# A change to a kernel

A Trainium2 kernel in raw Bass for eight cores. Each change is traced through the code before it is run; then its result is given, and at the end why.

## The inputs

From the reference program:

~~~python
kernel_name = 'mk_recurrent_d1_jaxref_1024_3e0338'
def setup_inputs(seed: int = 0):
    np.random.seed(seed)
    _w = jnp.asarray
    def _L0_attn_setup():
        import jax, jax.numpy as jnp
        import numpy as np
        B, S, D = (8, 2048, 1024)
        key = jax.random.key(seed)
        k1, k2, k3, k4 = jax.random.split(key, 4)
        return {'hidden_states': jax.random.normal(k1, (B, S, D), dtype=jnp.float32), 'w_dec_attn': jax.random.normal(k2, (D, D), dtype=jnp.float32), 'w_out': jax.random.normal(k3, (D, 2 * D), dtype=jnp.float32) * 0.02, 'b_out': jnp.zeros((D,), dtype=jnp.float32)}
    _L0_attn_in = _L0_attn_setup()
    def _L0_ffn_setup():
        import jax, jax.numpy as jnp
        import numpy as np
        HIDDEN = 1024
        INTER = 4096
        N_EXPERTS = 8
        TOP_K = 2
        INIT_STD = 0.02
        key = jax.random.key(seed)
        ks = jax.random.split(key, 6)
        x = jax.random.normal(ks[0], (2, 1024, HIDDEN), dtype=jnp.float32)
        Wg = jax.random.normal(ks[1], (N_EXPERTS, HIDDEN), dtype=jnp.float32) * INIT_STD
        W1 = jax.random.normal(ks[2], (N_EXPERTS, HIDDEN, INTER), dtype=jnp.float32) * INIT_STD
        b1 = jnp.zeros((N_EXPERTS, INTER), dtype=jnp.float32)
        W2 = jax.random.normal(ks[3], (N_EXPERTS, INTER, HIDDEN), dtype=jnp.float32) * INIT_STD
        b2 = jnp.zeros((N_EXPERTS, HIDDEN), dtype=jnp.float32)
        return {'x': x, 'Wg': Wg, 'W1': W1, 'b1': b1, 'W2': W2, 'b2': b2}
    _L0_ffn_in = _L0_ffn_setup()
    _d = {
        "L0_attn_hidden_states": _L0_attn_in["hidden_states"],
        "L0_attn_w_dec_attn": _L0_attn_in["w_dec_attn"],
        "L0_attn_w_out": _L0_attn_in["w_out"],
        "L0_attn_b_out": _L0_attn_in["b_out"],
        "L0_ffn_Wg": _L0_ffn_in["Wg"],
        "L0_ffn_W1": _L0_ffn_in["W1"],
        "L0_ffn_b1": _L0_ffn_in["b1"],
        "L0_ffn_W2": _L0_ffn_in["W2"],
        "L0_ffn_b2": _L0_ffn_in["b2"],
    }
    _x0 = _d["L0_attn_hidden_states"]
    _d["L0_attn_hidden_states"] = jax.random.normal(jax.random.fold_in(jax.random.key(seed), 1), (2, 8192, 1024), dtype=_x0.dtype)
    del _x0
    return _d
~~~

## The kernel

This version passes the check below. Parts that the changes do not touch are left out, as marked.

~~~python
from contextlib import ExitStack
import numpy as np
import ml_dtypes
import concourse.bass as bass
import concourse.mybir as mybir
from concourse.bass_utils import run_bass_kernel_spmd
F32 = mybir.dt.float32
BF16 = mybir.dt.bfloat16
I32 = mybir.dt.int32
U8 = mybir.dt.uint8
AF = mybir.ActivationFunctionType
ALU = mybir.AluOpType
AX = mybir.AxisListType
D = 1024
NE = 8
S = 8192
TQ = 2048
NQT = 16
NEG = -3.0e38
KB = 1024
NB = 24
WID = [128 if b % 3 == 1 else 256 for b in range(NB)]
TILE0 = [sum(WID[:b]) // 128 for b in range(NB + 1)]
NTILE = TILE0[NB]
NSLOT = NTILE * 128
NPC = 32
NWROW = NE * 16 * 128
UNITS = [(c2, qt) for c2 in range(8) for qt in range(2 * c2, NQT)]
NU = len(UNITS)
PAIR_U0 = [min(u for u in range(NU) if UNITS[u][0] == c) for c in range(8)] + [NU]
def n_chunks(u):
    c2, qt = UNITS[u]
    return 1 if qt == 2 * c2 else 2
# ... lines 34 to 52 stand in the diff
    d_w1, d_w2 = din("W1r", [NWROW + 128, 2048]), din("W2r", [NWROW + 128, 2048])
    d_b1, d_b2 = din("b1T", [128, 256]), din("b2", [NE, D])
    d_idb = din("ident_bf", [128, 128], BF16)
    d_cb = din("cnst_bf", [128, 256], BF16)
# ... lines 57 to 64 stand in the diff
            return e(nc.semaphore(name))
        rA = e(nc.sbuf_tensor("rA", [128, 32 * KB], U8))
        rB = e(nc.sbuf_tensor("rB", [128, 32 * KB], U8))
        rC = e(nc.sbuf_tensor("rC", [128, 64 * KB], U8))
        rD = e(nc.sbuf_tensor("rD", [128, 64 * KB], U8))
        idb = e(nc.sbuf_tensor("idb", [128, 128], BF16))
        cb = e(nc.sbuf_tensor("cb", [128, 256], BF16))
        cf = e(nc.sbuf_tensor("cf", [128, 64], F32))
# ... lines 73 to 79 left out
        pbuf = e(nc.sbuf_tensor("pbuf", [128, 2 * 1024], BF16))
# ... lines 81 to 84 left out
        widx = e(nc.sbuf_tensor("widx", [128, NB * 16], I32))
# ... lines 86 to 91 stand in the diff
        q_fm = part(rB, 0, 32 * KB, BF16)
        ctx = part(rC, 0, 64 * KB, F32)
# ... lines 94 to 136 stand in the diff
        psK = e(nc.psum_tensor("psK", [128, 1024], BF16))
        TK = [psT, psK]
# ... lines 139 to 151 stand in the diff
        t_s, t_p, t_pv = sem("t_s"), sem("t_p"), sem("t_pv")
# ... lines 153 to 160 stand in the diff
        a_e, a_p, a_h, a_ta, a_si = sem("a_e"), sem("a_p"), sem("a_h"), sem("a_ta"), sem("a_si")
        block = e(nc.Block())
        @block.sync
        def _(sp):
# ... lines 165 to 223 stand in the diff
                    sp.dma_start(out=d_ctx[qt * 128:(qt + 1) * 128, :], in_=cnb[:, :]).then_inc(o_ctx, 16)
            def load_f(qt):
                sl = qt % 4
                sp.dma_start(out=f_xT[sl], in_=d_xT[:, qt * 1024:(qt + 1) * 1024]).then_inc(l_f[sl], 16)
                sp.dma_start(out=f_ctx[sl], in_=d_ctx[qt * 128:(qt + 1) * 128, :]).then_inc(l_f[sl], 16)
            def load_fx(qt):
                sp.dma_start(out=f_x[qt % 4], in_=d_xq[qt * 128:(qt + 1) * 128, :]).then_inc(l_fx[qt % 4], 16)
            for b in range(NB):
                if b + 2 < NB:
                    load_xg(b + 2)
# ... lines 234 to 241 stand in the diff
                        load_fx(qt)
                for n in range(TILE0[b], TILE0[b + 1]):
                    sp.wait_ge(v_o, n + 1)
                    sp.dma_start(out=d_os[n * 128:(n + 1) * 128, :], in_=ost[n % 4]).then_inc(o_os[n % 4], 16)
            for qt in range(NQT):
# ... lines 247 to 253 left out
                sp.wait_ge(v_out, qt + 1)
                sp.dma_start(out=d_y[qt * 128:(qt + 1) * 128, :], in_=f_x[sl]).then_inc(o_y[sl], 16)
            for sl in range(4):
                sp.wait_ge(o_y[sl], 16 * 4)
        @block.gpsimd
        def _(g):
            last_slot, last_w = g.to_reg(NSLOT - 1), g.to_reg(NWROW - 1)
            g.dma_start(out=wgT[:, :], in_=d_wg).then_inc(l_wg, 16)
# ... lines 262 to 267 stand in the diff
                for sl in (slot1, slot2):
                    g.indirect_dma_start(
                        out=d_xs, out_offset=bass.IndirectOffsetOnAxis(ap=sl[:, tt:tt + 1], axis=0),
                        in_=xn_tm[:, tt * 1024:(tt + 1) * 1024], in_offset=None,
                        bounds_check=last_slot).then_inc(o_sc, 16)
# ... lines 273 to 279 stand in the diff
                    out=ring[k], out_offset=None, in_=d_w1 if k < 16 else d_w2,
                    in_offset=bass.IndirectOffsetOnAxis(ap=widx[:, j:j + 1], axis=0),
                    bounds_check=last_w, oob_is_err=False).then_inc(l_w[k], 16)
# ... lines 283 to 298 stand in the diff
                        fetch(b + 1, k)
                    if b:
                        g.wait_ge(t_w, (b - 1) * 16 + k + 1)
# ... lines 302 to 311 stand in the diff
            for qt in range(NQT):
# ... lines 313 to 319 left out
        @block.tensor
# ... lines 321 to 335 stand in the diff
            t.wait_ge(l_c, 2 * 16)
            for i in range(4):
                turn(i)
            t.wait_ge(l_wdec, 8 * 16)
            for n in range(32):
                ts, fcp = divmod(n, 8)
                if fcp == 0:
                    t.wait_ge(v_xT, 4 * ts + 4)
# ... lines 344 to 353 left out
                elif n < 16:
                    if n == 12:
                        t.wait_ge(l_wg, 16)
                    for qt in range(4 * (n - 12), 4 * (n - 12) + 4):
                        t.wait_ge(v_xT, qt + 1)
                        for fc in range(8):
                            x = t.matmul(psX[:, qt * 8:(qt + 1) * 8],
# ... lines 361 to 394 stand in the diff
                t.wait_ge(a_e, u + 1)
# ... lines 396 to 401 left out
            def pv(u):
                c2, qt = UNITS[u]
                nk = 4 * n_chunks(u)
                t.wait_ge(a_p, u + 1)
# ... lines 406 to 417 stand in the diff
            scores(0, 0)
# ... lines 419 to 433 left out
            def first(b, ich):
# ... lines 435 to 440 left out
                if m >= 2:
# ... lines 442 to 447 stand in the diff
                                 xg[b % 2][:, fc * wid:(fc + 1) * wid], start=(fc == 0), stop=(fc == 7))
                x.then_inc(t_h, 1)
            def second(b, ich):
# ... lines 451 to 453 left out
                t.wait_ge(a_h, b * 32 + ich + 1)
# ... lines 455 to 468 left out
                if ich % 2 == 1:
                    x.then_inc(t_w, 1)
            for ich in range(32):
# ... lines 472 to 477 stand in the diff
                        second(b, i - 2)
            def turn_c(qt):
                sl = qt % 2
                t.wait_ge(l_f[qt % 4], 32 * (qt // 4 + 1))
# ... lines 482 to 488 stand in the diff
                x.then_inc(t_cT, 1)
# ... lines 490 to 496 stand in the diff
                if qt >= 2:
# ... lines 498 to 521 left out
        def _(v):
            steps = [0]
            def step(inst):
                inst.then_inc(v_step, 1)
                steps[0] += 1
                v.wait_ge(v_step, steps[0])
            def stat(i):
                so = (i % 4) * 16
                sl, turn = xs_at(i)
                v.wait_ge(l_x[sl], 16 * turn)
                if i >= 4:
                    v.wait_ge(a_xn, i - 3)
                step(v.bn_stats(stats[:, so:so + 6], xst[xs_at(i)[0]][:, 0:512]))
                step(v.bn_stats(stats[:, so + 6:so + 12], xst[xs_at(i)[0]][:, 512:1024]))
                step(v.bn_aggr(stats[:, so + 12:so + 14], stats[:, so:so + 12]))
# ... lines 537 to 561 stand in the diff
                return a.rearrange("p (t e) -> p t e", e=8)
            def by_t(a):
                return a.unsqueeze(2).to_broadcast([128, 16, 8])
            L, eq, oh1, oh2, L2, pos, cnt, incl, base = (arr(k) for k in range(9))
            oh = rt[:, 256:512].rearrange("p (t e) -> p t e", e=8)
            col = rt[:, 1280:1536]
            m1, r1, m2, r2, d12, ex = (col[:, k * 16:(k + 1) * 16] for k in range(6))
            slots, n_t, n_p, odd = col[:, 96:128], col[:, 128:136], col[:, 136:144], col[:, 144:152]
            over, over_to, ebf2 = col[:, 152:160], col[:, 184:192], col[:, 160:184]
            wide = rt[:, 1536:1920]
            last, over2, free, nth = wide[:, 0:8], wide[:, 8:16], wide[:, 16:56], wide[:, 56:96]
# ... lines 573 to 582 stand in the diff
            step(v.tensor_copy(L, psX[:, 0:128]))
# ... lines 584 to 590 left out
            step(v.scalar_tensor_tensor(L2, oh1, -1.0e30, L, ALU.mult, ALU.add))
# ... lines 592 to 604 stand in the diff
            step(v.tensor_tensor_scan(incl, rst, cnt, 0.0, ALU.mult, ALU.add))
            step(v.tensor_tensor(base, incl, cnt, ALU.subtract))
# ... lines 607 to 612 stand in the diff
                return a.unsqueeze(2).to_broadcast([128, n, m])
            def cols_of(a, n, m):
                return a.unsqueeze(1).to_broadcast([128, n, m])
# ... lines 616 to 658 left out
            step(v.tensor_tensor(tmp, place, tile, ALU.subtract))
# ... lines 660 to 692 stand in the diff
                sc = psS[:, (u % 2) * 1024:(u % 2) * 1024 + 512 * n_chunks(u)]
                v.wait_ge(t_s, u + 1)
# ... lines 695 to 701 left out
                else:
                    v.scalar_tensor_tensor(nm[:, k:k + 1], mx, -1.0, nm[:, k - 1:k], ALU.mult, ALU.min).then_inc(v_nm, 1)
            def rescale(u):
                c2, qt = UNITS[u]
                k = qt * 8 + c2
# ... lines 707 to 716 stand in the diff
                if is_last(u):
# ... lines 718 to 725 left out
                    v.tensor_scalar_mul(cnb[:, :], c_t, lsum[:, 8:9]).then_inc(v_cn, 1)
            v.wait_ge(l_k, 4 * 16)
            softmax(0)
            for u in range(NU):
                new = key_tiles(u - 1) if u else []
                for i in new[0:1]:
# ... lines 732 to 737 stand in the diff
                    stat(i)
# ... lines 739 to 741 left out
            def b1_of(b):
# ... lines 743 to 748 left out
                v.reduce_sum(b1s[:, (b % 3) * 32:(b % 3 + 1) * 32], b1tmp.rearrange("p (i e) -> p i e", e=8),
                             axis=AX.X).then_inc(v_b1, 1)
# ... lines 751 to 755 left out
            for b in range(NB):
                if b + 2 < NB:
                    b1_of(b + 2)
                for k in range(WID[b] // 128):
# ... lines 760 to 762 left out
                    else:
# ... lines 764 to 777 stand in the diff
                sl, sf = qt % 2, qt % 4
# ... lines 779 to 794 left out
        def _(s):
            steps = [0]
            def step(inst):
                inst.then_inc(a_step, 1)
                steps[0] += 1
                s.wait_ge(a_step, steps[0])
            def norm(i):
                so = (i % 4) * 16
                var, neg, nb = stats[:, so + 13:so + 14], stats[:, so + 12:so + 13], stats[:, so + 14:so + 15]
                s.wait_ge(v_var, i + 1)
                step(s.activation(var, var, AF.Ln, bias=eps))
                step(s.activation(var, var, AF.Exp, scale=-0.5))
                step(s.activation(nb, neg, AF.Identity, scale=var))
# ... lines 808 to 834 stand in the diff
# ... lines 835 to 849 left out
            for u in range(NU):
# ... lines 851 to 853 left out
                for i in key_tiles(u):
                    norm(i)
# ... lines 856 to 862 stand in the diff
                    s.wait_ge(t_w, (b - 1) * 16)
                for ich in range(32):
                    s.wait_ge(t_h, b * 32 + ich + 1)
                    s.activation(h_sb[b % 2][:, ich * WID[b]:(ich + 1) * WID[b]], HB[ich % 2][:, 0:WID[b]], AF.Gelu,
                                 bias=b1s[:, (b % 3) * 32 + ich:(b % 3) * 32 + ich + 1]).then_inc(a_h, 1)
            s.wait_ge(t_w, NB * 16)
# ... lines 869 to 877 left out
def _host_inputs(inputs):
    def arr(name):
        return np.ascontiguousarray(np.asarray(inputs[name]), dtype=np.float32)
# ... lines 881 to 886 left out
    cf = np.zeros((128, 496), dtype=np.float32)
# ... lines 888 to 918 left out
# ... lines 919 to 929 stand in the diff
# ... lines 930 to 942 left out
~~~

## The check

Each version is built for the chip and then run in the instruction-level simulator with its race detector on. The run must end, and the outputs must be finite and agree with the reference within bounds. A version can fail by a data race, a semaphore race, a deadlock, NaN or inf, wrong values, a read of memory that it has not written, or a refusal by the build. The simulator fills memory that was never written with NaN and refuses most reads of bytes that still belong to an earlier tile.

## Change 1, to the kernel above

~~~diff
--- before.py
+++ after.py
@@ -34,19 +34,31 @@
 def is_last(u):
     c2, qt = UNITS[u]
     return qt // 2 == c2
+def _plan():
+    order, unit = [(c, j) for c in range(2) for j in (1, 2, 3)], [-1] * 6
+    of7 = [(c, j) for c in (14, 15) for j in (1, 2, 3)]
+    for p in range(7):
+        u0, n = PAIR_U0[p], 16 - 2 * p
+        if p < 6:
+            order += [(c, j) for c in (2 * p + 2, 2 * p + 3) for j in (1, 2, 3)]
+            unit += [u0 + i * (n - 2) // 6 for i in range(6)]
+        if p >= 4:
+            order += of7[2 * (p - 4):2 * (p - 4) + 2]
+            unit += [u0 + (n - 2 if p < 6 else 0) + i for i in range(2)]
+    return order, unit
+ORDER, BEGIN = _plan()
+NFIRST = NQT + 6
+NXT = NQT + len(ORDER)
+READY = [NQT + 1 + max(i for i, (c, _) in enumerate(ORDER) if c // 2 == p) for p in range(8)]
 def key_tiles(u):
-    c2, qt = UNITS[u]
-    if c2 == 7:
-        return []
-    nun = 16 - 2 * c2
-    return [16 + (c2 + 1) * 8 + i for i in range(8) if i * (nun - 2) // 8 == u - PAIR_U0[c2]]
+    return [NQT + i for i, at in enumerate(BEGIN) if at == u]
 def build_nc():
     nc = bass.Bass("TRN2", target_bir_lowering=False)
     def din(name, shape, dt=F32):
         return nc.dram_tensor(name, shape, dt, kind="ExternalInput").ap()
     def scratch(name, shape, dt=BF16):
         return nc.dram_tensor(name, shape, dt, kind="Internal").ap()
-    d_xq, d_xk = din("xq", [TQ, D]), din("xk", [S, D])
+    d_xq, d_xk = din("xq", [TQ, D]), din("xk", [S - TQ, D])
     d_mask = din("masks", [2, 128, 512], BF16)
     d_wdec, d_wout = din("w_dec", [8, 128, D]), din("w_out", [16, 128, D])
     d_bout, d_wg = din("b_out", [1, D]), din("WgT", [128, 64])
@@ -57,8 +69,8 @@
     d_cf = din("cnst_f", [128, 496])
     d_y = nc.dram_tensor("y", [TQ, D], F32, kind="ExternalOutput").ap()
     d_xs, d_os = scratch("x_sorted", [NSLOT, D]), scratch("o_sorted", [NSLOT, D])
-    d_xT, d_ctx = scratch("xT_own", [128, NQT * D]), scratch("ctx_own", [TQ, D])
-    d_gT = scratch("gates_T", [NE, TQ])
+    d_xT, d_xn = scratch("xT_own", [128, NQT * D]), scratch("xn_own", [128, NQT * D])
+    d_ctx = scratch("ctx_own", [TQ, D])
     with ExitStack() as stack:
         e = stack.enter_context
         def sem(name):
@@ -86,6 +98,7 @@
         zero = cnb
         gw = e(nc.sbuf_tensor("gw", [128, 32], F32))
         b1s = e(nc.sbuf_tensor("b1s", [128, 96], F32))
+        gate_b = e(nc.sbuf_tensor("gate_b", [128, 128], BF16))
         def part(r, lo, size, dt):
             return r[:, lo:lo + size].bitcast(dt)
         xT = part(rA, 0, 32 * KB, BF16)
@@ -94,43 +107,47 @@
         wdec = part(rC, 16 * KB, 16 * KB, BF16)
         xn_tm = part(rC, 32 * KB, 32 * KB, BF16)
         h_sb = [part(rC, 0, 16 * KB, BF16), part(rB, 0, 16 * KB, BF16)]
-        wout = [part(rC, i * 2 * KB, 2 * KB, BF16) for i in range(8)]
-        wout += [part(rB, (16 + i * 2) * KB, 2 * KB, BF16) for i in range(8)]
-        xg = [part(rA, 12 * KB, 4 * KB, BF16), part(rC, 16 * KB, 4 * KB, BF16)]
+        wout = [part(rB, (16 + i * 2) * KB, 2 * KB, BF16) for i in range(8)]
+        wout += [part(rC, i * 2 * KB, 2 * KB, BF16) for i in range(8)]
+        xg = [part(rA, 12 * KB, 4 * KB, BF16), part(rC, 44 * KB, 4 * KB, BF16)]
         ost = [part(rC, 20 * KB + i * 2 * KB, 2 * KB, BF16) for i in range(4)]
-        kfm = [part(rD, i * 16 * KB, 8 * KB, BF16) for i in range(4)]
-        ktm = [part(rD, i * 16 * KB + 8 * KB, 8 * KB, BF16) for i in range(4)]
-        rt = part(rD, 32 * KB, 8 * KB, F32)
-        gT_st = part(rD, 56 * KB, 4 * KB, BF16)
-        xst = [part(rD, 40 * KB + i * 4 * KB, 4 * KB, F32) for i in range(4)]
+        c_at = [(rD, c % 4 * 16 * KB) for c in range(14)] + [(rC, 0), (rC, 16 * KB)]
+        kfm = [part(r, lo, 8 * KB, BF16) for r, lo in c_at]
+        ktm = [part(r, lo + 8 * KB, 8 * KB, BF16) for r, lo in c_at]
+        xst = [part(rD, (32 + i * 4) * KB, 4 * KB, F32) for i in range(4)]
+        xst += [part(rC, i * 4 * KB, 4 * KB, F32) for i in range(4)]
         xst += [part(rA, i * 4 * KB, 4 * KB, F32) for i in range(3)]
         ring = [part(rA, (16 + i * 4) * KB, 4 * KB, BF16) for i in range(4)]
-        ring += [part(rC, (28 + i * 4) * KB, 4 * KB, BF16) for i in range(5)]
-        ring += [part(rD, i * 4 * KB, 4 * KB, BF16) for i in range(16)]
+        ring += [part(rC, (32 + i * 4) * KB, 4 * KB, BF16) for i in range(3)]
+        ring += [part(rD, (32 + i * 4) * KB, 4 * KB, BF16) for i in range(8)]
+        ring += [part(rD, i * 4 * KB, 4 * KB, BF16) for i in range(8)]
+        ring += [part(rA, i * 4 * KB, 4 * KB, BF16) for i in range(3)]
+        ring += [part(rC, 16 * KB, 4 * KB, BF16), part(rC, 28 * KB, 4 * KB, BF16)]
         ring += [part(rC, (48 + i * 4) * KB, 4 * KB, BF16) for i in range(4)]
-        ring += [part(rA, i * 4 * KB, 4 * KB, BF16) for i in range(3)]
         b1all = masks[:, 0:512].bitcast(F32)
         b1tmp = pbuf[:, 512:1024].bitcast(F32)
-        f_x = [part(rD, i * 4 * KB, 4 * KB, F32) for i in range(4)]
-        f_xT = [part(rD, (16 + i * 2) * KB, 2 * KB, BF16) for i in range(4)]
-        f_ctx = [part(rA, (16 + i * 2) * KB, 2 * KB, BF16) for i in range(4)]
-        f_cT = [part(rA, (24 + i * 2) * KB, 2 * KB, BF16) for i in range(2)]
-        f_gT = part(rA, 28 * KB, 4 * KB, BF16)
-        f_y = [part(rC, (28 + i * 4) * KB, 4 * KB, F32) for i in range(2)]
-        f_th = [part(rC, (36 + i * 2) * KB, 2 * KB, BF16) for i in range(2)]
-        f_sg = [part(rC, (40 + i * 2) * KB, 2 * KB, BF16) for i in range(2)]
-        f_b2, f_bo = part(rC, 44 * KB, 2 * KB, BF16), part(rC, 46 * KB, 2 * KB, BF16)
-        f_o1 = [part(rD, (28 + i * 2) * KB, 2 * KB, BF16) for i in range(4)]
-        f_o2 = [part(rD, (36 + i * 2) * KB, 2 * KB, BF16) for i in range(4)]
+        f_x = [part(rD, (32 + i * 4) * KB, 4 * KB, F32) for i in range(4)]
+        f_xT = [part(rD, (48 + i * 2) * KB, 2 * KB, BF16) for i in range(4)]
+        f_ctx = [part(rD, (56 + i * 2) * KB, 2 * KB, BF16) for i in range(4)]
+        f_cT = [part(rA, (16 + i * 2) * KB, 2 * KB, BF16) for i in range(2)]
+        f_gT = part(rA, 20 * KB, 4 * KB, BF16)
+        f_b2, f_bo = part(rA, 24 * KB, 2 * KB, BF16), part(rA, 26 * KB, 2 * KB, BF16)
+        f_th = [part(rC, (32 + i * 2) * KB, 2 * KB, BF16) for i in range(2)]
+        f_sg = [part(rC, (36 + i * 2) * KB, 2 * KB, BF16) for i in range(2)]
+        f_y = [part(rC, (40 + i * 4) * KB, 4 * KB, F32) for i in range(2)]
+        f_o1 = [part(rD, (4 + i * 2) * KB, 2 * KB, BF16) for i in range(4)]
+        f_o2 = [part(rD, (12 + i * 2) * KB, 2 * KB, BF16) for i in range(4)]
         tri, ones = cb[:, 0:128], cb[:, 128:256]
         eps, mp1 = cf[:, 0:1], cf[:, 2:4]
         pidx, iota8, ebf = cf[:, 8:24], cf[:, 24:32], cf[:, 40:64]
-        cf_r = part(rD, 60 * KB, 432 * 4, F32)
+        rt = part(rD, 48 * KB, 8 * KB, F32)
+        cf_r = part(rD, 56 * KB, 432 * 4, F32)
+        big = part(rD, 60 * KB, 4 * KB, F32)
         rst, tie, thr1, thr2 = cf_r[:, 0:128], cf_r[:, 128:256], cf_r[:, 256:272], cf_r[:, 272:280]
         pairs_of, place40, count24 = cf_r[:, 280:312], cf_r[:, 312:352], cf_r[:, 352:376]
         own24, first8 = cf_r[:, 376:400], cf_r[:, 400:408]
         def xs_at(i):
-            return (i % 4, i // 4 + 1) if i < 24 else (4 + (i - 24) % 3, (i - 24) // 3 + 1)
+            return (i % 8, i // 8 + 1) if i < NFIRST else (8 + (i - NFIRST) % 3, (i - NFIRST) // 3 + 1)
         psS = e(nc.psum_tensor("psS", [128, 2048], F32))
         psX = e(nc.psum_tensor("psX", [128, 1024], F32))
         psT = e(nc.psum_tensor("psT", [128, 1024], BF16))
@@ -139,13 +156,14 @@
         HB = [psT[:, :].bitcast(F32), psK[:, :].bitcast(F32)]
         psO = [psS[:, 0:1024], psS[:, 1024:2048], psX[:, :]]
         l_c, l_k, l_wg, l_wdec = sem("l_c"), sem("l_k"), sem("l_wg"), sem("l_wdec")
-        l_x = [sem(f"l_x{i}") for i in range(7)]
+        l_x = [sem(f"l_x{i}") for i in range(11)]
+        l_own = [sem("l_own0"), sem("l_own1")]
         l_w = [sem(f"l_w{i}") for i in range(NPC)]
         l_xg, l_b1 = [sem("l_xg0"), sem("l_xg1")], sem("l_b1")
-        l_wo, l_fc, l_gT = sem("l_wo"), sem("l_fc"), sem("l_gT")
+        l_wo, l_fc = sem("l_wo"), sem("l_fc")
         l_f = [sem(f"l_f{i}") for i in range(4)]
         l_fx, l_o = [sem(f"l_fx{i}") for i in range(4)], [sem(f"l_o{i}") for i in range(4)]
-        o_fill, o_sc, o_sp, o_gT, o_ctx = (sem(n) for n in ("o_fill", "o_sc", "o_sp", "o_gT", "o_ctx"))
+        o_fill, o_sc, o_xT, o_xn, o_ctx = (sem(n) for n in ("o_fill", "o_sc", "o_xT", "o_xn", "o_ctx"))
         o_os = [sem(f"o_os{i}") for i in range(4)]
         o_y = [sem(f"o_y{i}") for i in range(4)]
         t_xT, t_q, t_lg, t_rt, t_gT = (sem(n) for n in ("t_xT", "t_q", "t_lg", "t_rt", "t_gT"))
@@ -153,8 +171,8 @@
         t_h, t_w, t_o = sem("t_h"), sem("t_w"), sem("t_o")
         t_cT, t_out, t_yb = sem("t_cT"), sem("t_out"), sem("t_yb")
         v_step, v_zero, v_var, v_xT = sem("v_step"), sem("v_zero"), sem("v_var"), sem("v_xT")
-        v_mask, v_gd, v_gate, v_cnt, v_gT, v_slot, v_widx = (
-            sem(n) for n in ("v_mask", "v_gd", "v_gate", "v_cnt", "v_gT", "v_slot", "v_widx"))
+        v_mask, v_gd, v_cnt, v_gT, v_slot, v_widx = (
+            sem(n) for n in ("v_mask", "v_gd", "v_cnt", "v_gT", "v_slot", "v_widx"))
         v_nm, v_cx, v_cn, v_b1 = sem("v_nm"), sem("v_cx"), sem("v_cn"), sem("v_b1")
         v_o, v_cT, v_y, v_out = sem("v_o"), sem("v_cT"), sem("v_y"), sem("v_out")
         a_step, a_xn, a_q, a_ge = sem("a_step"), sem("a_xn"), sem("a_q"), sem("a_ge")
@@ -165,59 +183,76 @@
             def load_x(i):
                 sl, turn = xs_at(i)
                 if turn > 1:
-                    sp.wait_ge(a_xn, i - 3 if i < 24 else i - 2)
-                src = d_xq[i * 128:(i + 1) * 128, :] if i < 16 else d_xk[(i - 16) * 128:(i - 15) * 128, :]
+                    sp.wait_ge(a_xn, i - 7 if i < NFIRST else i - 2)
+                src = d_xq[i * 128:(i + 1) * 128, :] if i < 16 else d_xk[(3 * ORDER[i - 16][0] + ORDER[i - 16][1] - 1) * 128:
+                                                                         (3 * ORDER[i - 16][0] + ORDER[i - 16][1]) * 128, :]
                 sp.dma_start(out=xst[sl], in_=src).then_inc(l_x[sl], 16)
             load_x(0)
             sp.dma_start(out=cf[:, :], in_=d_cf[:, 0:64]).then_inc(l_c, 16)
             sp.dma_start(out=idb[:, :], in_=d_idb).then_inc(l_c, 16)
             for i in range(1, 4):
                 load_x(i)
-            for i in range(4, 8):
+            sp.wait_ge(l_wdec, 4 * 16)
+            for i in range(4, 16):
                 load_x(i)
             sp.dma_start(out=cb[:, :], in_=d_cb).then_inc(l_k, 16)
             for i in range(2):
                 sp.dma_start(out=masks[:, i * 512:(i + 1) * 512], in_=d_mask[i]).then_inc(l_k, 16)
             sp.dma_start(out=cf_r, in_=d_cf[:, 64:496]).then_inc(l_k, 16)
-            for i in range(8, 16):
+            for i in range(16, NFIRST):
                 load_x(i)
-            sp.wait_ge(v_zero, 1)
-            nr = NSLOT // 128
-            xs3 = d_xs.rearrange("(p r) d -> p r d", p=128)
-            for i in range(6):
-                lo, hi = nr * i // 6, nr * (i + 1) // 6
-                sp.dma_start(out=xs3[:, lo:hi, :],
-                             in_=zero[:, :].unsqueeze(1).to_broadcast([128, hi - lo, 1024])).then_inc(o_fill, 16)
-            for i in range(16, 22):
+            sp.wait_ge(v_xT, 2)
+            for c in range(2):
+                sp.dma_start(out=ktm[c][:, 0:1024], in_=xn_tm[:, c * 1024:(c + 1) * 1024]).then_inc(l_own[0], 16)
+                sp.dma_start(out=kfm[c][:, 0:1024], in_=xT[:, c * 1024:(c + 1) * 1024]).then_inc(l_own[0], 16)
+            sp.wait_ge(v_xT, 8)
+            sp.dma_start(out=d_xT[:, 0:8192], in_=xT[:, 0:8192]).then_inc(o_xT, 16)
+            sp.wait_ge(t_q, 16)
+            sp.wait_ge(t_lg, 8)
+            sp.wait_ge(o_xT, 16)
+            sp.wait_ge(l_own[0], 64)
+            for i in key_tiles(0) + key_tiles(1):
                 load_x(i)
-            load_x(22)
-            load_x(23)
+            sp.wait_ge(a_xn, 16)
+            sp.dma_start(out=d_xn, in_=xn_tm).then_inc(o_xn, 16)
             sp.wait_ge(v_xT, 16)
-            sp.dma_start(out=d_xT, in_=xT).then_inc(o_sp, 16)
-            sp.wait_ge(v_gT, 1)
-            sp.dma_start(out=d_gT, in_=gT_st[0:8, :]).then_inc(o_gT, 16)
-            sp.wait_ge(t_q, 32)
-            sp.wait_ge(t_lg, 16)
-            sp.wait_ge(o_sp, 16)
+            sp.dma_start(out=d_xT[:, 8192:16384], in_=xT[:, 8192:16384]).then_inc(o_xT, 16)
+            def load_own(p):
+                for c in (2 * p, 2 * p + 1):
+                    sp.dma_start(out=ktm[c][:, 0:1024], in_=d_xn[:, c * 1024:(c + 1) * 1024]).then_inc(l_own[p % 2], 16)
+                    sp.dma_start(out=kfm[c][:, 0:1024], in_=d_xT[:, c * 1024:(c + 1) * 1024]).then_inc(l_own[p % 2], 16)
             def load_xg(b):
                 if b >= 2:
                     sp.wait_ge(t_h, 32 * (b - 1))
                 sp.dma_start_transpose(out=xg[b % 2][:, 0:8 * WID[b]].rearrange("p (c n) -> p c n", c=8),
                                        in_=d_xs[TILE0[b] * 128:TILE0[b + 1] * 128, :]).then_inc(l_xg[b % 2], 16)
             for u in range(NU):
-                if u == 0:
-                    for i in key_tiles(0) + key_tiles(1):
-                        load_x(i)
-                if u == 16:
-                    sp.wait_ge(o_sc, 32 * 16)
-                    load_xg(0)
-                    sp.dma_start(out=b1all, in_=d_b1).then_inc(l_b1, 16)
-                if u == PAIR_U0[3] + 2:
-                    sp.wait_ge(v_cn, 5)
-                    load_xg(1)
                 if u + 2 < NU:
                     for i in key_tiles(u + 2):
                         load_x(i)
+                if u == 4:
+                    sp.wait_ge(a_xn, NFIRST)
+                    sp.wait_ge(v_widx, 1)
+                    sp.wait_ge(o_xn, 16)
+                    sp.wait_ge(o_xT, 2 * 16)
+                    load_own(1)
+                for p in range(2, 7):
+                    if u == PAIR_U0[p - 1] + 1:
+                        sp.wait_ge(t_pv, PAIR_U0[p - 1])
+                        load_own(p)
+                if u == PAIR_U0[5] + 2:
+                    sp.wait_ge(v_cn, 8)
+                    sp.wait_ge(l_own[1], 3 * 64)
+                    load_own(7)
+                if u == 16:
+                    sp.wait_ge(o_sc, 32 * 16)
+                    sp.wait_ge(t_q, 32)
+                    sp.wait_ge(t_lg, 16)
+                    load_xg(0)
+                    sp.dma_start(out=b1all, in_=d_b1).then_inc(l_b1, 16)
+                if u == PAIR_U0[5] + 3:
+                    sp.wait_ge(v_cn, 12)
+                    load_xg(1)
                 if is_last(u):
                     qt = UNITS[u][1]
                     sp.wait_ge(v_cn, qt + 1)
@@ -234,8 +269,6 @@
                 if b == NB - 1:
                     sp.wait_ge(t_h, NB * 32)
                     sp.wait_ge(o_ctx, NQT * 16)
-                    sp.wait_ge(o_gT, 16)
-                    sp.dma_start(out=f_gT[0:8, :], in_=d_gT).then_inc(l_gT, 16)
                     for qt in range(4):
                         load_f(qt)
                     for qt in range(4):
@@ -262,6 +295,14 @@
             g.wait_ge(l_x[1], 16)
             for fc in range(8):
                 g.dma_start(out=wdec[:, fc * 1024:(fc + 1) * 1024], in_=d_wdec[fc]).then_inc(l_wdec, 16)
+            g.wait_ge(l_x[xs_at(NFIRST - 1)[0]], 16 * xs_at(NFIRST - 1)[1])
+            g.wait_ge(v_zero, 1)
+            nr = NSLOT // 128
+            xs3 = d_xs.rearrange("(p r) d -> p r d", p=128)
+            for i in range(6):
+                lo, hi = nr * i // 6, nr * (i + 1) // 6
+                g.dma_start(out=xs3[:, lo:hi, :],
+                            in_=zero[:, :].unsqueeze(1).to_broadcast([128, hi - lo, 1024])).then_inc(o_fill, 16)
             g.wait_ge(v_slot, 2)
             g.wait_ge(o_fill, 6 * 16)
             for tt in range(NQT):
@@ -273,7 +314,7 @@
             g.wait_ge(v_widx, 1)
             g.wait_ge(t_q, 32)
             g.wait_ge(t_lg, 16)
-            g.wait_ge(o_sp, 16)
+            g.wait_ge(o_xT, 2 * 16)
             def fetch(b, k):
                 j = b * 16 + k % 16
                 g.indirect_dma_start(
@@ -283,16 +324,22 @@
             for k in range(NPC):
                 if k == 4:
                     g.wait_ge(v_cn, 12)
-                elif k == 9:
+                elif k == 7:
+                    g.wait_ge(t_pv, PAIR_U0[6])
+                elif k == 15:
                     g.wait_ge(t_pv, PAIR_U0[7])
-                elif k == 17:
+                elif k == 23:
+                    g.wait_ge(a_xn, NXT)
+                elif k == 26:
                     g.wait_ge(t_pv, NU)
-                elif k == 25:
+                elif k == 28:
                     g.wait_ge(v_cn, NQT)
-                elif k == 29:
-                    g.wait_ge(a_xn, 80)
                 fetch(0, k)
             for b in range(NB):
+                if b == 2:
+                    g.wait_ge(t_s, NU)
+                    for fc in range(8):
+                        g.dma_start(out=wout[fc], in_=d_wout[fc]).then_inc(l_wo, 16)
                 for k in range(16):
                     if b + 1 < NB:
                         g.wait_ge(t_h, b * 32 + 2 * k + 2)
@@ -302,10 +349,10 @@
                         fetch(b, 16 + k)
             g.wait_ge(t_h, NB * 32)
             g.wait_ge(t_w, (NB - 1) * 16)
-            for fc in range(16):
-                g.dma_start(out=wout[fc], in_=d_wout[fc]).then_inc(l_wo, 16)
             g.dma_start(out=f_b2[0:8, :], in_=d_b2).then_inc(l_fc, 16)
             g.dma_start(out=f_bo[0:1, :], in_=d_bout).then_inc(l_fc, 16)
+            for fc in range(8, 16):
+                g.dma_start(out=wout[fc], in_=d_wout[fc]).then_inc(l_wo, 16)
             g.wait_ge(t_w, NB * 16)
             for i in range(4):
                 g.wait_ge(o_os[i], 16 * (NTILE // 4))
@@ -321,15 +368,18 @@
         def _(t):
             def turn(i):
                 t.wait_ge(a_xn, i + 1)
-                if 2 <= i < 24:
-                    t.wait_ge(v_xT, i - 1)
+                if i < NFIRST:
+                    bank = TK[i % 2]
+                    if i >= 2:
+                        t.wait_ge(v_xT, i - 1)
+                else:
+                    bank = psK
+                    t.wait_ge(v_xT, i)
                 if i < 16:
                     src = xn_tm[:, i * 1024:(i + 1) * 1024]
                 else:
-                    src = ktm[(i - 16) // 4 % 4][:, (i % 4) * 1024:(i % 4 + 1) * 1024]
-                bank = TK[i % 2] if i < 24 else psK
-                if i >= 24:
-                    t.wait_ge(v_xT, i)
+                    c, j = ORDER[i - 16]
+                    src = ktm[c][:, j * 1024:(j + 1) * 1024]
                 for fc in range(8):
                     x = t.transpose(bank[:, fc * 128:(fc + 1) * 128], src[:, fc * 128:(fc + 1) * 128], idb[:, :])
                 x.then_inc(t_xT, 1)
@@ -361,34 +411,30 @@
                                          xT[:, qt * 1024 + fc * 128: qt * 1024 + (fc + 1) * 128],
                                          wgT[:, fc * 8:(fc + 1) * 8], start=(fc == 0), stop=(fc == 7))
                         x.then_inc(t_lg, 1)
-                elif n == 18:
+                elif n == 20:
                     t.wait_ge(l_k, 4 * 16)
                     t.wait_ge(v_mask, 1)
                     mask = rt[:, 1920:1984].bitcast(BF16)
                     t.matmul(psX[:, 0:128], tri, mask, start=True, stop=True)
                     t.matmul(psX[:, 512:640], ones, mask, start=True, stop=True).then_inc(t_rt, 1)
-                elif n == 23:
-                    t.wait_ge(v_gate, 1)
-                    t.wait_ge(v_cnt, 1)
-                    for qt in range(NQT):
-                        x = t.transpose(psX[0:8, :].bitcast(BF16)[:, qt * 128:(qt + 1) * 128],
-                                        rt[:, 1984:2048].bitcast(BF16)[:, qt * 8:(qt + 1) * 8], idb[:, :])
-                    x.then_inc(t_gT, 1)
-                if n >= 24:
-                    turn(16 + n - 24)
+                if 14 <= n < 18:
+                    turn(16 + n - 14)
+                elif 23 <= n < 25:
+                    turn(20 + n - 23)
             def scores(u, c):
                 c2, qt = UNITS[u]
                 if c >= n_chunks(u):
                     return
                 if c == 0:
-                    t.wait_ge(v_xT, 16 + 8 * (c2 + 1))
+                    t.wait_ge(v_xT, READY[c2])
+                    t.wait_ge(l_own[c2 % 2], 64 * (c2 // 2 + 1))
                     if u >= 2:
                         t.wait_ge(a_e, u - 1)
+                keys = kfm[2 * c2 + c].rearrange("p (t c n) -> p t c n", t=4, c=8)
                 for fc in range(8):
                     x = t.matmul(psS[:, (u % 2) * 1024 + c * 512:(u % 2) * 1024 + (c + 1) * 512],
                                  q_fm[:, fc * 2048 + qt * 128: fc * 2048 + (qt + 1) * 128],
-                                 kfm[(2 * c2 + c) % 4][:, fc * 512:(fc + 1) * 512],
-                                 start=(fc == 0), stop=(fc == 7))
+                                 keys[:, :, fc, :], start=(fc == 0), stop=(fc == 7))
                 if c == n_chunks(u) - 1:
                     x.then_inc(t_s, 1)
             def turn_p(u):
@@ -406,12 +452,12 @@
                 if u:
                     t.wait_ge(v_cx, u)
                 else:
-                    t.wait_ge(v_gT, 1)
+                    t.wait_ge(v_cnt, 1)
                 for k in range(nk):
                     for dh in range(2):
                         x = t.matmul(psX[:, dh * 512:(dh + 1) * 512], ptb[:, k * 128:(k + 1) * 128],
-                                     ktm[(2 * c2 + k // 4) % 4][:, (k % 4) * 1024 + dh * 512:
-                                                                (k % 4) * 1024 + (dh + 1) * 512],
+                                     ktm[2 * c2 + k // 4][:, (k % 4) * 1024 + dh * 512:
+                                                          (k % 4) * 1024 + (dh + 1) * 512],
                                      start=(k == 0), stop=(k == nk - 1))
                 x.then_inc(t_pv, 1)
             t.wait_ge(a_q, 32)
@@ -442,6 +488,7 @@
                     t.wait_ge(a_h, m - 1)
                 elif m == 0:
                     t.wait_ge(a_p, NU)
+                    t.wait_ge(v_xT, NXT)
                 for fc in range(8):
                     x = t.matmul(HB[ich % 2][:, 0:wid],
                                  ring[k][:, fc * 256 + (ich % 2) * 128: fc * 256 + (ich % 2 + 1) * 128],
@@ -472,6 +519,13 @@
                 first(0, ich)
             for b in range(NB):
                 for i in range(34):
+                    if b == NB - 1 and i == 4:
+                        t.wait_ge(a_h, NB * 32)
+                        for qt in range(NQT):
+                            x = t.transpose(TK[qt // 8][0:8, qt % 8 * 128:(qt % 8 + 1) * 128],
+                                            gate_b[:, qt * 8:(qt + 1) * 8], idb[:, :])
+                            if qt % 8 == 7:
+                                x.then_inc(t_gT, 1)
                     if b + 1 < NB and i < 32:
                         first(b + 1, i)
                     if i >= 2:
@@ -482,7 +536,7 @@
                 if qt >= 2:
                     t.wait_ge(v_cT, qt - 1)
                 else:
-                    t.wait_ge(a_h, NB * 32)
+                    t.wait_ge(v_gT, qt + 1)
                 for fc in range(8):
                     x = t.transpose(TK[sl][:, fc * 128:(fc + 1) * 128], f_ctx[qt % 4][:, fc * 128:(fc + 1) * 128],
                                     idb[:, :])
@@ -490,7 +544,6 @@
             turn_c(0)
             t.wait_ge(l_wo, 16 * 16)
             t.wait_ge(l_fc, 2 * 16)
-            t.wait_ge(l_gT, 16)
             t.wait_ge(v_o, NTILE)
             for qt in range(NQT):
                 sl = qt % 2
@@ -537,25 +590,19 @@
                 v.tensor_tensor(stats[:, so + 12:so + 14], stats[:, so + 12:so + 14], mp1, ALU.mult).then_inc(v_var, 1)
             def evac(i):
                 v.wait_ge(t_xT, i + 1)
-                if i < 24:
-                    bank = TK[i % 2]
-                else:
-                    bank = psK
+                bank = TK[i % 2] if i < NFIRST else psK
                 if i < 16:
                     v.tensor_copy(xT[:, i * 1024:(i + 1) * 1024], bank[:, :]).then_inc(v_xT, 1)
                 else:
-                    dst = kfm[(i - 16) // 4 % 4].rearrange("p (c n) -> p c n", c=8)
-                    v.tensor_copy(dst[:, :, (i % 4) * 128:(i % 4 + 1) * 128],
-                                  bank[:, :].rearrange("p (c n) -> p c n", c=8)).then_inc(v_xT, 1)
+                    c, j = ORDER[i - 16]
+                    v.tensor_copy(kfm[c][:, j * 1024:(j + 1) * 1024], bank[:, :]).then_inc(v_xT, 1)
             v.memset(zero[:, :], 0.0).then_inc(v_zero, 1)
             step(v.memset(alpha[:, :], 0.0))
             v.wait_ge(l_c, 2 * 16)
-            for i in range(NQT):
+            for i in range(NFIRST):
                 stat(i)
-                if i >= 2:
+                if 2 <= i < 20:
                     evac(i - 2)
-            evac(NQT - 2)
-            evac(NQT - 1)
             def arr(k):
                 return rt[:, k * 128:(k + 1) * 128]
             def te(a):
@@ -573,10 +620,8 @@
             where, b_nth, b_over = wide[:, 96:120], wide[:, 120:144], wide[:, 144:168]
             rank, t_last, t_over, t_own = (wide[:, 192 + k * 32:224 + k * 32] for k in range(4))
             tile, place = wide[:, 320:352], wide[:, 352:384]
-            big = pbuf[:, :].bitcast(F32)
             tmp, tmp2 = big[:, 960:992], big[:, 992:1024]
             mask_b = rt[:, 1920:1984].bitcast(BF16)
-            gate_b = rt[:, 1984:2048].bitcast(BF16)
             g1, g2 = gw[:, 0:16], gw[:, 16:32]
             v.wait_ge(t_lg, 16)
             v.wait_ge(l_k, 4 * 16)
@@ -592,13 +637,15 @@
             choose(L2, m2, r2, oh2)
             v.tensor_tensor(mask_b, oh1, oh2, ALU.add).then_inc(v_mask, 1)
             v.tensor_tensor(d12, m2, m1, ALU.subtract).then_inc(v_gd, 1)
+            evac(18)
+            evac(19)
             v.wait_ge(a_ge, 1)
             step(v.tensor_scalar_add(d12, ex, 1.0))
             step(v.reciprocal(g1, d12))
             step(v.tensor_tensor(g2, ex, g1, ALU.mult))
             step(v.tensor_tensor(te(eq), te(oh1), by_t(g1), ALU.mult))
             step(v.tensor_tensor(te(L2), te(oh2), by_t(g2), ALU.mult))
-            v.tensor_tensor(gate_b, eq, L2, ALU.add).then_inc(v_gate, 1)
+            step(v.tensor_tensor(gate_b[:, :], eq, L2, ALU.add))
             v.wait_ge(t_rt, 1)
             et = "p (e t) -> p e t"
             step(v.tensor_copy(cnt.rearrange(et, t=16), psX[:, 512:640].rearrange("p (t e) -> p e t", e=8)))
@@ -607,6 +654,8 @@
             v.tensor_tensor(te(pos), base.rearrange("p (e t) -> p t e", t=16), te(psX[:, 0:128]),
                             ALU.add).then_inc(v_cnt, 1)
             v.wait_ge(v_cnt, 1)
+            evac(20)
+            evac(21)
             def grid(n, m):
                 return big[:, 0:n * m].rearrange("p (n m) -> p n m", m=m)
             def rows_of(a, n, m):
@@ -660,33 +709,26 @@
             step(v.scalar_tensor_tensor(slots, tmp, 128.0, rank, ALU.mult, ALU.add))
             v.tensor_copy(slot1[:, :], slots[:, 0:16]).then_inc(v_slot, 1)
             v.tensor_copy(slot2[:, :], slots[:, 16:32]).then_inc(v_slot, 1)
-            b3, n4 = b_nth.rearrange("p (e k) -> p e k", k=3), nth[:, 0:32].rearrange("p (e k) -> p e k", k=4)
-            step(v.tensor_copy(b3[:, :, 0:1], n4[:, :, 0:1]))
-            step(v.tensor_copy(b3[:, :, 1:2], nth[:, 32:40].unsqueeze(2)))
-            step(v.tensor_copy(b3[:, :, 2:3], n4[:, :, 2:3]))
-            step(v.tensor_tensor(grid(24, 8), rows_of(b_nth, 24, 8), cols_of(over_to, 24, 8), ALU.is_gt))
-            step(v.reduce_sum(b_over, grid(24, 8), axis=AX.X))
-            step(v.tensor_scalar(tmp[:, 0:24], b_over, 8.0, None, ALU.is_lt))
-            step(v.scalar_tensor_tensor(tmp[:, 0:24], b_nth, 0.0, tmp[:, 0:24], ALU.is_gt, ALU.mult))
-            step(v.tensor_tensor(b_over, b_over, own24, ALU.subtract))
-            step(v.tensor_tensor(b_over, b_over, tmp[:, 0:24], ALU.mult))
-            step(v.tensor_tensor(ebf, own24, b_over, ALU.add))
-            same = col[:, 224:224 + NB - 1]
-            step(v.tensor_tensor(same, ebf[:, 1:NB], ebf[:, 0:NB - 1], ALU.is_equal))
-            step(v.tensor_copy(ebf2, ebf))
-            step(v.scalar_tensor_tensor(ebf2[:, 1:NB], same, 8.0, ebf[:, 1:NB], ALU.mult, ALU.add))
-            w5 = wide[:, 0:16 * NB].rearrange("p (b j) -> p b j", j=16)
-            step(v.scalar_tensor_tensor(w5, ebf2.unsqueeze(2).to_broadcast([128, NB, 16]), 2048.0,
-                                        pidx.unsqueeze(1).to_broadcast([128, NB, 16]), ALU.mult, ALU.add))
-            v.tensor_scalar_min(widx[:, :], wide[:, 0:16 * NB], cf[:, 4:5]).then_inc(v_widx, 1)
-            v.wait_ge(t_gT, 1)
-            v.tensor_copy(gT_st[0:8, :], psX[0:8, :].bitcast(BF16)).then_inc(v_gT, 1)
-            for i in range(16, 24):
-                stat(i)
-                if i >= 18:
-                    evac(i - 2)
-            evac(22)
-            evac(23)
+            def tables():
+                b3, n4 = b_nth.rearrange("p (e k) -> p e k", k=3), nth[:, 0:32].rearrange("p (e k) -> p e k", k=4)
+                step(v.tensor_copy(b3[:, :, 0:1], n4[:, :, 0:1]))
+                step(v.tensor_copy(b3[:, :, 1:2], nth[:, 32:40].unsqueeze(2)))
+                step(v.tensor_copy(b3[:, :, 2:3], n4[:, :, 2:3]))
+                step(v.tensor_tensor(grid(24, 8), rows_of(b_nth, 24, 8), cols_of(over_to, 24, 8), ALU.is_gt))
+                step(v.reduce_sum(b_over, grid(24, 8), axis=AX.X))
+                step(v.tensor_scalar(tmp[:, 0:24], b_over, 8.0, None, ALU.is_lt))
+                step(v.scalar_tensor_tensor(tmp[:, 0:24], b_nth, 0.0, tmp[:, 0:24], ALU.is_gt, ALU.mult))
+                step(v.tensor_tensor(b_over, b_over, own24, ALU.subtract))
+                step(v.tensor_tensor(b_over, b_over, tmp[:, 0:24], ALU.mult))
+                step(v.tensor_tensor(ebf, own24, b_over, ALU.add))
+                same = col[:, 224:224 + NB - 1]
+                step(v.tensor_tensor(same, ebf[:, 1:NB], ebf[:, 0:NB - 1], ALU.is_equal))
+                step(v.tensor_copy(ebf2, ebf))
+                step(v.scalar_tensor_tensor(ebf2[:, 1:NB], same, 8.0, ebf[:, 1:NB], ALU.mult, ALU.add))
+                w5 = wide[:, 0:16 * NB].rearrange("p (b j) -> p b j", j=16)
+                step(v.scalar_tensor_tensor(w5, ebf2.unsqueeze(2).to_broadcast([128, NB, 16]), 2048.0,
+                                            pidx.unsqueeze(1).to_broadcast([128, NB, 16]), ALU.mult, ALU.add))
+                v.tensor_scalar_min(widx[:, :], wide[:, 0:16 * NB], cf[:, 4:5]).then_inc(v_widx, 1)
             def softmax(u):
                 c2, qt = UNITS[u]
                 k = qt * 8 + c2
@@ -707,10 +749,14 @@
                 c_t = ctx[:, qt * 1024:(qt + 1) * 1024]
                 v.wait_ge(t_pv, u + 1)
                 if c2 == 0:
-                    if qt == 4:
+                    if qt == 0:
+                        v.wait_ge(a_xn, NFIRST)
+                    elif qt == 4:
                         v.wait_ge(t_q, 32)
                     elif qt == 8:
                         v.wait_ge(o_sc, 32 * 16)
+                        v.wait_ge(o_xn, 16)
+                        v.wait_ge(l_own[0], 64)
                     v.tensor_copy(c_t, psX[:, :]).then_inc(v_cx, 1)
                 else:
                     v.scalar_tensor_tensor(c_t, c_t, alpha[:, k:k + 1], psX[:, :], ALU.mult, ALU.add).then_inc(v_cx, 1)
@@ -732,6 +778,8 @@
                     evac(i)
                 if u + 1 < NU:
                     softmax(u + 1)
+                if u == 0:
+                    tables()
                 for i in new[1:2]:
                     evac(i)
                 for i in key_tiles(u):
@@ -764,14 +812,16 @@
                         v.wait_ge(t_w, (b + 1) * 16)
                     if n >= 4:
                         v.wait_ge(o_os[n % 4], 16 * (n // 4))
+                    if b == NB - 1 and k == 0:
+                        for half in range(2):
+                            v.wait_ge(t_gT, half + 1)
+                            v.tensor_copy(f_gT[0:8, half * 1024:(half + 1) * 1024], TK[half][0:8, :]).then_inc(v_gT, 1)
                     v.tensor_copy(ost[n % 4], psO[n % 3]).then_inc(v_o, 1)
             def evac_c(qt):
                 sl = qt % 2
                 v.wait_ge(t_cT, qt + 1)
                 if qt >= 2:
                     v.wait_ge(t_out, qt - 1)
-                else:
-                    v.wait_ge(t_w, NB * 16)
                 v.tensor_copy(f_cT[sl], TK[sl][:, :]).then_inc(v_cT, 1)
             evac_c(0)
             for qt in range(NQT):
@@ -808,27 +858,28 @@
                 if i < 16:
                     dst = xn_tm[:, i * 1024:(i + 1) * 1024]
                 else:
-                    dst = ktm[(i - 16) // 4 % 4][:, (i % 4) * 1024:(i % 4 + 1) * 1024]
-                    if i == 28:
-                        s.wait_ge(o_gT, 16)
-                    if i >= 48:
-                        s.wait_ge(t_pv, PAIR_U0[(i - 16) // 8 - 1])
+                    c, j = ORDER[i - 16]
+                    dst = ktm[c][:, j * 1024:(j + 1) * 1024]
+                    if c == 3:
+                        s.wait_ge(v_widx, 1)
+                    elif 4 <= c < 14:
+                        s.wait_ge(t_pv, PAIR_U0[c // 2 - 1])
+                    elif c >= 14:
+                        s.wait_ge(v_cn, 8)
                 s.activation(dst, xst[xs_at(i)[0]], AF.Identity, scale=var, bias=nb).then_inc(a_xn, 1)
             s.wait_ge(l_c, 2 * 16)
-            for i in range(6):
+            for i in range(5):
                 norm(i)
             for n in range(32):
                 ts, fcp = divmod(n, 8)
-                if n < 10:
-                    norm(6 + n)
+                if n < 17:
+                    norm(5 + n)
                 s.wait_ge(t_q, n + 1)
                 s.copy(q_fm[:, fcp * 2048 + ts * 512: fcp * 2048 + (ts + 1) * 512],
                        psS[:, (n % 4) * 512:(n % 4 + 1) * 512]).then_inc(a_q, 1)
-                if n == 17:
+                if n == 19:
                     s.wait_ge(v_gd, 1)
                     s.activation(rt[:, 1360:1376], rt[:, 1344:1360], AF.Exp).then_inc(a_ge, 1)
-                if 22 <= n < 30:
-                    norm(16 + n - 22)
             def softmax(u):
                 c2, qt = UNITS[u]
                 k = qt * 8 + c2
@@ -856,7 +907,7 @@
             for b in range(NB):
                 s.wait_ge(v_b1, b + 1)
                 if b == 0:
-                    s.wait_ge(v_cn, NQT)
+                    s.wait_ge(t_pv, NU)
                 elif b == 1:
                     s.wait_ge(t_s, NU)
                 else:
@@ -919,11 +970,13 @@
     i, j = np.arange(128)[:, None], np.arange(512)[None, :]
     for core in range(8):
         s, m = core // 4, core % 4
-        allow = np.broadcast_to(j < m * 128 + i, (2, 128, 512)).copy()
+        tiles = [m] + [n for n in range(4) if n != m]
+        pos = np.array(tiles)[j // 128] * 128 + j % 128
+        allow = np.broadcast_to(pos < m * 128 + i, (2, 128, 512)).copy()
         if m == 0:
             allow[0, 0, 0] = True
         im = dict(shared)
-        im["xk"] = np.ascontiguousarray(x[s])
+        im["xk"] = np.ascontiguousarray(x[s].reshape(16, 4, 128, D)[:, tiles[1:]]).reshape(S - TQ, D)
         im["xq"] = np.ascontiguousarray(x[s].reshape(16, 4, 128, D)[:, m]).reshape(TQ, D)
         im["masks"] = np.where(allow, np.float32(0.0), np.float32(NEG)).astype(ml_dtypes.bfloat16)
         in_maps.append(im)
~~~

### Trace

1. Hunks in order.
- `_plan` builds `ORDER` and `BEGIN`, and `NFIRST`, `NXT`, `READY` are new; `d_xk` holds 6144 rows; `d_xn` is added and `d_gT` dropped.
- Buffers are re-placed: `c_at` (chunks 14 and 15 in rC), eleven `xst` slots, `ring`, `wout`, `xg[1]` and the `f_*` buffers; `gate_b` is new; `rt`, `cf_r`, `big` move to rD 48-64 KiB.
- `l_x` grows to 11, `l_own` is added, and `o_xT`/`o_xn` replace `o_sp`/`o_gT`.
- SP: new load order, `l_wdec` pacing wait, `load_own`.
- Pool: fill moved here, new fetch thresholds, `wout` split.
- PE: turns at n 14-17 and 23-24, routing at 20, keys by tile, late gate transposes.
- DVE: loop to 22, `tables()`, `f_gT` copies. ACT: new norm schedule. Host: own tile first.

2. Plan. `PAIR_U0` = 0, 16, 30, 42, 52, 60, 66, 70, 72. `order` has 6+36+6 = 48 entries and `unit` the same; `NXT` = 64. The units are 0,2,4,7,9,11; 16..26 by 2; 30,31,33,35,36,38; 42,43,44,46,47,48; 52..59; 60,60,61,62,62,63,64,65; 66,67. They never decrease and hold at most two per unit, which suits `new[0:1]`, `new[1:2]`. `READY` is 22 for pair 0, 60 for pair 6, 64 for pair 7. The last tile of pair 6 is evacuated in DVE's u = 64, before `softmax(66)` at u = 65.

3. Staging slots. Tile 8 returns to slot 0 and waits `a_xn` ≥ 1; tile 21 is slot 5, turn 3, and waits 14; tile 25 reuses slot 8 and waits 23, the norm of tile 22. All match. Slots 8-10 lie on xT tiles 0-5; SP waits `t_q` 16, `t_lg` 8, `o_xT` 16 and `l_own[0]` 64 before tile 22, which covers all readers of those tiles.

4. Could PE, ACT and DVE block each other in the projection loop? `turn(16)` at n=14 needs norm 16, which ACT runs at n=11 after `t_q` 11. `turn(19)` at n=17 needs norm 19 (ACT n=14) and `v_xT` 18, given by `evac(17)` in DVE's i=19. PE n=20 waits `v_mask`, which needs `t_lg` 16 from n=15. `a_ge` needs `t_q` 20, that is n=19, before the mask wait. `turn(20)` needs `v_xT` 19, and `evac(18)` stands just after `v_gd`. No cycle is visible; lines 344-353, with the turns of n below 12, are left out.

5. Region rD 32-64 KiB. `load_own(1)` writes over xst 0-3, `rt`, `cf_r` and `big`. SP at u=4 waits `a_xn` 22 and `v_widx`; ACT waits `v_widx` for chunk 3. DVE's `tables()` runs at u=0 and ends in `v_widx`. Chunk 2's ktm lies on xst 2-3, last read by norm 19 and its statistics, which precede norm 22. These lines order every reuse.

6. Chunks 14 and 15 on ctx rows 0-7: ACT and SP both wait `v_cn` 8, which comes when qt 7 is normalised at u=43. `load_own(7)` also waits `l_own[1]` 192, so pair 5's wait cannot be met by it. Pair 7 waits 64·4 = 256, pair 6 the same on `l_own[0]`. Each set of four DMAs is waited at its full total, and the next set on the same semaphore is issued only after that wait, so `l_own` is sound.

7. Weights ring: k=4..6 (rC 32-44, ctx 8-10) after `v_cn` 12; k=7..14 (rD 32-64) after `t_pv` 66, pair 5 done; k=15..22 after 70; 23-25 (xst 8-10) after `a_xn` 64; 26-27 (chunk 15) after `t_pv` 72; 28-31 after `v_cn` 16. `xg[1]` on ctx 11 waits `v_cn` 12. Each overlap has its wait.

8. Final phase. `f_x`, `f_xT` and `f_ctx` lie on ring 7-14, all W1 slots, and SP waits `t_h` NB·32. `f_gT` is ring[1]; its transposes follow `a_h` NB·32. `wout[8:]` on `h_sb[0]` follows `t_w` 23·16, after block 22, its last user. `turn_c(0)` and `turn_c(1)` wait `v_gT` 1 and 2, so banks psT and psK are drained. The removed `t_w` wait of `evac_c` leaves no gap: `f_cT` now lies on W1 slot 0, and `evac_c` still waits `t_cT`, which PE raises after all matmuls of `first` and `second`.

9. PSUM psX: `pv(0)` now waits `v_cnt`, and `pos` is the last reader of psX before it. psK for tile 22 waits `v_xT` 22. Ordered.

10. Keys and mask: `keys[:, :, fc, :]` is 4 by 128 = 512 columns. xk row block 3c+j-1 matches the host's reshape; position 0 is the own tile, and `pos` uses the same list. Values agree.

11. The fill moved to Pool waits `v_zero`; `zero = cnb`. Whether the first write of `cnb` waits for `o_fill` stands in lines 718-725, left out. Nothing is concluded from it.

12. Semaphore waits below a total. SP now has `sp.wait_ge(l_wdec, 4 * 16)` before `load_x(4)`. Pool issues eight DMAs back to back, `g.dma_start(out=wdec[:, fc * 1024:...], in_=d_wdec[fc]).then_inc(l_wdec, 16)`, all on one semaphore with no wait between them; the total is 128. Which increments make 64? The Trainium skill's DMA page says 16 engines finish independently, each posting +1, and that two in-flight DMAs sharing a semaphore let a wait pass on the later one's early increments. So 64 can be met by parts of all eight.

13. Is that closed by a line? Nothing between the eight DMAs orders them, and SP's wait is not at the total. Printed waits elsewhere take whole groups (`l_k` 64, `o_fill` 96, `o_sc` 512, PE's `l_wdec` 128) or ordered single steps: the second `o_xT` DMA is issued only after SP saw 16. The wait guards no bytes: xst 4-7 at rC 0-16 KiB do not touch wdec at 16-32. So no data race follows, yet the wait itself can be met by different increments.

14. Weighing. Apart from `cnb` in step 11, memory reuse, counts and values close under printed lines. The one open fault is the partial wait on `l_wdec`, present on every schedule and met near the start, before tile 4 is loaded. The forecast is a report of a semaphore race there. The doubt is whether the detector treats one queue's increments as ordered.

Verdict before the run: it fails with a semaphore race (chance of passing: 36 in 100).

### Result

The version failed with a semaphore race.

~~~text
SemaphoreRace: SP (I-52) waits for semaphore $103 l_wdec >= 64, which can be met by Pool (I-505) (incremented it to 16), Pool (I-506) (incremented it to 32), Pool (I-507) (incremented it to 48), Pool (I-508) (incremented it to 64) and also by Pool (I-509) (incremented it to 80), Pool (I-510) (incremented it to 96), Pool (I-511) (incremented it to 112), Pool (I-512) (incremented it to 128): on hardware the wait may pass after either.
~~~

## Trying a fix

Step 12 found it: SP (I-52) is `sp.wait_ge(l_wdec, 4 * 16)`, and Pool (I-505) to (I-512) are the eight `wdec` DMAs. A repair must count all eight. Waiting at the total keeps the pacing wait and needs no second semaphore.

~~~diff
--- before.py
+++ after.py
@@ -193,5 +193,5 @@
             for i in range(1, 4):
                 load_x(i)
-            sp.wait_ge(l_wdec, 4 * 16)
+            sp.wait_ge(l_wdec, 8 * 16)
             for i in range(4, 16):
                 load_x(i)
~~~

At 128 the wait counts every increment of `l_wdec`, so none is left to meet it in another's place. Pool needs only `l_x[1]` first, and tile 1 is loaded ahead of the wait, so no cycle arises. The remaining risk is a second fault behind this one, chiefly `cnb`, which the moved fill reads and whose guard likely stands in left-out lines. The other printed partial waits looked ordered, so passing is more likely than not. Chance of passing: 77 in 100.

The patched version passed the check.

The run confirms that the full-count wait clears the report and that no second fault shows in the simulator; the patched version was not run on a chip. It cures the race but over-orders: tiles 4 to 15 now wait for all eight loads. "A repair must count all eight" is false: loads 0 to 3 could have their own semaphore at Pool's `.then_inc`, with SP waiting for its total of 64 and PE for the totals of both semaphores, which keeps the half-way point. The forecast's `cnb` guard remained a guess.

## Why change 1 failed

The deciding rule is in the message and in the Trainium skill's DMA page: engines finish independently, so DMAs in flight on one semaphore can fill one another's count. Before the change only PE's wait for the whole total is printed on `l_wdec`, and a total has no such mixture.

On a chip the early pass would be real, but SP's wait guards no bytes: tiles 4 to 15 go to rD 32-48 KiB or rC 0-16 KiB, `wdec` is at rC 16-32 KiB, and PE waited for the full 128 before reading. By the code only the pacing would shift; not run.

The trace in hindsight. The trace's verdict was right, and steps 12 and 13 decided it: "64 can be met by parts of all eight".

Step 13's "xst 4-7 at rC 0-16 KiB" is right, and step 5's statement that the ktm of chunk 2 lies on xst 2-3 also holds: chunk 2 starts at rD 32 KiB, its ktm at 40, where xst 2 starts.

Step 5 is false in one detail. `load_own(1)` writes only columns `0:1024`, the first 2 KiB, of each `kfm` and `ktm` of chunks 2 and 3, so it touches xst 0, xst 2, `rt` and `cf_r`, but not xst 1, xst 3 or `big`. Those are overwritten by the later ACT and DVE tile writes of the same chunks; for xst 3 and `big` the norm order and the `v_widx` wait that the step names still order the reuse, and for xst 1 `evac`'s wait on `t_xT` does.

Step 2's plan recounts to 48 entries in each list, and step 6's totals of 256 hold.

Step 4 rests partly on left-out PE lines and step 11 on left-out `cnb` lines. The pass of the patched version, which keeps all of that, settles both doubts for the simulator. The race message itself settles step 14's doubt: the detector does not treat one queue's increments as ordered.

To carry over. For a wait on a DMA semaphore, find every increment that the threshold does not count. Each must be ordered after the wait, or after all the increments that the wait counts. Where one is ordered after neither, add that order, raise the threshold to count it, or give the waited group its own semaphore.
